# A change to a kernel

A Trainium2 kernel in raw Bass. Each change is traced through the code before it is run; then its result is given, and at the end why.

## The inputs

From the reference program:

~~~python
kernel_name = 'mk_xattn_ffn_d1_seqx_r4_72ed70'
~~~

The reference program's inputs, by name, type and shape:

~~~text
x: float32 [2, 1024, 256]
ctx_1024: float32 [2, 154, 256]
L0_xattn_Wq: float32 [256, 256]
L0_xattn_bq: float32 [256]
L0_xattn_Wkv: float32 [256, 512]
L0_xattn_bkv: float32 [512]
L0_xattn_Wo: float32 [256, 256]
L0_xattn_bo: float32 [256]
L0_ffn_Wg: float32 [256, 8]
L0_ffn_bg: float32 [8]
L0_ffn_W1: float32 [8, 256, 1024]
L0_ffn_b1: float32 [8, 1024]
L0_ffn_W2: float32 [8, 1024, 256]
L0_ffn_b2: float32 [8, 256]
~~~

## The kernel

This version passes the check below. Parts that the changes do not touch are left out, as marked.

~~~python
import math
from contextlib import ExitStack
import numpy as np
import concourse.bass as bass
from concourse import mybir
P = 128
B, NQ, NK, D = 2, 1024, 154, 256
H, DH = 16, 16
E, F = 8, 1024
NT = B * NQ // P
DC = D // P
HG = 4
G = H // HG
GK = HG * NK
PAIR = 2 * NK
FLAT = H * NK
NC = -(-FLAT // P)
NU = NC // 4
DV = DH + 1
FC = F // P
LIST = B * NQ + P
NBLK = (2 * B * NQ - E) // P + E
SPARE = NBLK - 2 * B * NQ // P
XROWS = E * LIST + SPARE * P
ROW = 2 * D + 8
BIASES = 2 + HG + 4
UNITS = E * 4
EPS = 1e-5
KINK = NQ - NK
SX, SW = 2.0**8, 2.0**8
SCALE = 1 / math.sqrt(DH)
SQ, SK = 2.0**6 * SCALE, 2.0**8
SCTX = 2.0**6
S_SCORE = 2.0**14
S_ROW = 2.0**6
S_P, S_V, S_H = 2.0**8, 2.0**8, 2.0**6
SLOPES = [2.0 ** (-8.0 * (h + 1) / H) for h in range(H)]
C_ID, C_KINK, C_MASK = 0, P, P + 2 * NK
C_SLOPE = C_MASK + 2 * NC
C_IOTA = C_SLOPE + G
C_BLK = C_IOTA + E
C_HALF = C_BLK + NBLK
C_MINUS = C_HALF + 1
C_SW = C_MINUS + 1
C_ROW = C_SW + 1
C_KPOS = C_ROW + HG
C_END = C_KPOS + NK
H_ID, H_TRI, H_ONE = 0, P, 2 * P
H_ROW, H_BV, H_BASE, H_END = 3 * P, 4 * P, 5 * P, 5 * P + E
def group_of_unit(v):
    return (min(4 * P * (v + 1), FLAT) - 1) // GK
def constants():
    c = np.zeros((P, C_END), np.float32)
# ... lines 54 to 58 left out
    for ch in range(NC):
        f = ch * P + np.arange(P)
        h = f // NK
        first = ch * P // NK
        c[:, C_MASK + 2 * ch] = (h == first) & (f < FLAT)
        c[:, C_MASK + 2 * ch + 1] = (h == first + 1) & (f < FLAT)
    for j in range(HG):
        for g in range(G):
# ... lines 67 to 69 left out
    c[:, C_IOTA:C_IOTA + E] = np.arange(E)
    c[:, C_BLK:C_BLK + NBLK] = np.arange(NBLK)
    c[:, C_HALF] = -0.5
    c[:, C_MINUS] = -1.0
# ... lines 74 to 85 left out
    ids[:, NT] = 2 * B * NQ + np.arange(P)
    return c, h, ids
def program(nc, x, ctx_in, wq, bq, wkv, bkv, wo, bo, wg, bg, w1, b1, w2, b2, c32_in, c16_in, ids_in, out):
    f32, f16, i32, u32 = mybir.dt.float32, mybir.dt.float16, mybir.dt.int32, mybir.dt.uint32
    ALU = mybir.AluOpType
    ACT = mybir.ActivationFunctionType
    AX = mybir.AxisListType
    ds = bass.ds
    xlist = nc.dram_tensor("xlist", [XROWS, ROW // 2], i32, kind="Internal").ap()
    out_rows = out.rearrange("b n d -> (b n) d")
    x_rows = x.rearrange("b n d -> (b n) d")
    with ExitStack() as ctx:
        def sb(name, shape, dt):
            return ctx.enter_context(nc.sbuf_tensor(name, shape, dt))
        def sem(name):
            return ctx.enter_context(nc.semaphore(name))
        c32 = sb("c32", [P, C_END], f32)
        c16 = sb("c16", [P, H_END], f16)
        ids = sb("ids", [P, NT + 1], i32)
        wts = sb("wts", [P, E, 4, 2048], f16)
        stage = sb("stage", [P, 2, 1024], f32)
        b1T = sb("b1T", [P, E * FC], f32)
        pad_rows = sb("pad_rows", [P, ROW], f16)
        sched_f = sb("sched_f", [P, 3, NBLK + 1], f32)
        sched_i = sb("sched_i", [1, 2, NBLK + 1], i32)
        cnt_f = sb("cnt_f", [P, 6, E], f32)
        cnt_i = sb("cnt_i", [P, 3, E], i32)
# ... lines 113 to 161 left out
        def borrow(e, words16):
            n = e - (E - 2)
            at[n] += words16
            assert at[n] <= 8192
            return wts[:, e, :, :].rearrange("p a k -> p (a k)")[:, at[n] - words16:at[n]]
        def scratch(words16):
            return borrow(E - 2, words16)
        def late(words16):
            return borrow(E - 1, words16)
        wqa = late(2 * DC * H * 32).rearrange("p (s c h d) -> p s c h d", s=2, c=DC, h=H)
        xn = late(2 * D).bitcast(f32)
# ... lines 173 to 191 left out
        ps = ctx.enter_context(nc.psum_tensor("ps", [P, 8, 512], f32))
# ... lines 193 to 199 left out
        S = {n: sem(n) for n in """c_in ctx_in w_in bias_in z_bias z_pad z_cum z_kbd z_set padid x_in0 x_in1 xb_in0 xb_in1 list_init
# ... lines 201 to 205 left out
            cum_d rk_ps ohr_d pos_d gates tail_d scat0 scat1
            cnt_ps sched sched_done n_done pads b2_in
            xt_in0 xt_in1 xt_in2 xt_in3 xT_ps_d xT_done h_ps_d h_done hh_hi hh_lo y_ps_d yb_d wa_d wb_d ex_d y_done added""".split()}
        s = type("Sems", (), S)
        def wait(eng, semaphore, value):
            if not isinstance(value, int) or value > 0:
                eng.wait_ge(semaphore, value)
        def wait_alone(eng, semaphore, value):
            if not isinstance(value, int):
                eng.wait_ge(semaphore, value).then_inc(s.apart, 1)
            elif value > 0:
                eng.wait_ge(semaphore, value)
        def per_tile(i, par, each):
            return each * (i // 2) if isinstance(i, int) else each // 2 * (i - par)
        def turns(turn, loop):
            for i in range(-3, 5):
                turn(i, i % 2)
            with loop(5, 11, 2) as i:
                turn(i, 1)
                turn(i + 1, 0)
            for i in range(11, NT + 3):
                turn(i, i % 2)
        def tile(t):
            return t if not isinstance(t, int) or 0 <= t < NT else None
        def stages(i):
            return [tile(i + n) for n in (3, 2, 1, 0, -1, -2, -3)]
        def upto(t):
            return min(max(t + 1, 0), NT) if isinstance(t, int) else t + 1
        def first_row(i, par):
            return (i % B) * NQ + (i // B) * P if isinstance(i, int) else par * NQ + (i - par) * (P // B)
        def weight_units(i):
            if not isinstance(i, int):
                return []
            return {-3: range(0, 4), -2: range(4, 8), -1: range(8, 12), 14: range(28, 30), 16: range(30, 32)}.get(
                i, range(12 + 2 * i, 14 + 2 * i) if 0 <= i < 5 else range(2 * i, 2 * i + 2) if 11 <= i < 14 else [])
        def units_at(i, slot):
            units = list(weight_units(i))
            return units[slot:slot + 1] if len(units) > 2 else units[slot // 2:slot // 2 + 1] if slot in (1, 3) else []
        def by_pool(u):
            return u >= 12 and u % 2 == 1
        def unit_place(u, lo):
            if u % 4 < 2:
                return wts[:, u // 4, lo, (u % 2) * 1024:(u % 2 + 1) * 1024].rearrange("p (c k) -> p c k", c=4)
            return wts[:, u // 4, 2 + u % 2, :].rearrange("p (c s d) -> p c s d", c=4, s=2)[:, :, lo, :]
        def staged(u):
            return stage[:, u % 2, :].rearrange("p (c k) -> p c k", c=4)
        def per_block(t, slot):
            return 16 * (t // 4) if isinstance(t, int) else 4 * (t - slot)
        def blocks(step, loop, first):
            for t in range(first, 3):
                step(t, t % 4)
            with loop(3, NBLK - 7, 4) as t:
                for n in range(4):
                    step(t + n, (3 + n) % 4)
            for t in range(NBLK - 4, NBLK):
                step(t, t % 4)
        block = ctx.enter_context(nc.Block())
        @block.sync
        def _(sp):
            sp.dma_start(c32[:], c32_in).then_inc(s.c_in, 16)
            sp.dma_start(ctx_main, ctx_in[:, 0:P, :].rearrange("b k d -> k b d")).then_inc(s.ctx_in, 16)
            sp.dma_start(ctx_tail, ctx_in[:, P:NK, :].rearrange("b k d -> k b d")).then_inc(s.ctx_in, 16)
            sp.dma_start(c16[:], c16_in).then_inc(s.c_in, 16)
            sp.dma_start(ids[:], ids_in).then_inc(s.c_in, 16)
            sp.dma_start(wkv_raw, wkv.rearrange("(c p) n -> p c n", p=P)).then_inc(s.w_in, 16)
            sp.dma_start(wq_raw, wq.rearrange("(c p) n -> p c n", p=P)).then_inc(s.w_in, 16)
            sp.dma_start(wo_raw, wo.rearrange("(c p) n -> p c n", p=P)).then_inc(s.w_in, 16)
            sp.dma_start(wg_raw, wg.rearrange("(c p) n -> p c n", p=P)).then_inc(s.w_in, 16)
            sp.dma_start(bvf[0:1, :], bkv[D:2 * D].rearrange("(o n) -> o n", o=1)).then_inc(s.bias_in, 16)
            sp.dma_start(b1_raw, b1.rearrange("e (c p) -> (e c) p", p=P)).then_inc(s.bias_in, 16)
            sp.wait_ge(s.z_bias, 1)
            with nc.allow_non_contiguous_dma(reason="bias columns"):
                for j in range(HG):
                    part = slice(32 * j, 32 * j + DH)
                    sp.dma_start(kbias[part, :], bkv[0:D].rearrange("(g j d) -> j d g", j=HG, d=DH)[j]).then_inc(s.bias_in, 16)
            sp.dma_start(bq_bc, bq.rearrange("(o n) -> o n", o=1).to_broadcast([P, D])).then_inc(s.bias_in, 16)
            sp.dma_start(bk_bc, bkv[0:D].rearrange("(o n) -> o n", o=1).to_broadcast([P, D])).then_inc(s.bias_in, 16)
            sp.dma_start(bo_bc[:], bo.rearrange("(o n) -> o n", o=1).to_broadcast([P, D])).then_inc(s.bias_in, 16)
            sp.dma_start(bg_bc[:], bg.rearrange("(o n) -> o n", o=1).to_broadcast([P, E])).then_inc(s.bias_in, 16)
            def load_a(i, par):
                wait_alone(sp, s.xn_done, i - 1)
                sp.dma_start(xa[:, par, :], x_rows[ds(first_row(i, par), P), :]).then_inc(S[f"x_in{par}"], 16)
            def store(i, par):
                wait_alone(sp, s.x2_done, i + 1)
                sp.dma_start(out_rows[ds(first_row(i, par), P), :], xb[:, par, :]).then_inc(S[f"x2_out{par}"], 16)
            def load_b(i, par):
                wait_alone(sp, s.xn2_done, i - 1)
                wait_alone(sp, S[f"x2_out{par}"], per_tile(i, par, 16))
                sp.dma_start(xb[:, par, :], x_rows[ds(first_row(i, par), P), :]).then_inc(S[f"xb_in{par}"], 16)
            def load_w(u):
                e, n = u // 4, u % 2
                wait(sp, S[f"w_lo{n}"], u // 2)
                if u % 4 < 2:
                    sp.dma_start(stage[:, n, :], w1[e, n * P:(n + 1) * P, :]).then_inc(S[f"w_stage{n}"], 16)
                else:
                    sp.dma_start(stage[:, n, :].rearrange("p (c d) -> p c d", c=4),
                                 w2[e].rearrange("(c p) d -> p c d", p=P)[:, 4 * n:4 * n + 4, :]).then_inc(S[f"w_stage{n}"], 16)
# ... lines 303 to 308 left out
            def turn(i, par):
                f1, f2, sc, mt, b1, b2, b3 = stages(i)
                if isinstance(i, int) and i == 11:
                    for u in weight_units(i):
                        load_w(u)
                if tile(i + 4) is not None:
                    load_a(i + 4, par)
                if b2 is not None:
                    store(b2, par)
                if mt is not None:
                    load_b(mt, par)
                if isinstance(i, int):
                    for u in ([2, 3] if i == -3 else []) + list(weight_units(i + 1) if i != 10 else []):
                        load_w(u)
            turns(turn, sp.Fori)
            sp.wait_ge(s.scat0, 16 * NT)
            sp.wait_ge(s.scat1, 16 * NT)
            sp.wait_ge(s.list_init, 16 * SPARE)
            sp.wait_ge(s.n_done, 1)
            for e in range(E):
                n = sp.value_load(cnt_i[0:1, 0, e:e + 1], min_val=0, max_val=B * NQ)
                sp.dma_start(xlist[ds(n + e * LIST, P), :], pad_rows[:].bitcast(i32)).then_inc(s.pads, 16)
            sp.wait_ge(s.pads, 16 * E)
            sp.wait_ge(s.sched_done, 1)
            def load_block(t, slot):
                r = sp.value_load(sched_i[0:1, 0, ds(t, 1)], min_val=0, max_val=XROWS - P)
                wait_alone(sp, s.xT_ps_d, t - 3)
                wait_alone(sp, s.ex_d, t - 3)
                sp.dma_start(block_rows[slot].bitcast(i32), xlist[ds(r, P), :]).then_inc(S[f"xt_in{slot}"], 16)
            blocks(lambda t, slot: load_block(t + 4, slot) if not isinstance(t, int) or t + 4 < NBLK else None, sp.Fori, -4)
            sp.wait_ge(s.added, 16 * NBLK)
        @block.gpsimd
        def _(pool):
            pool.memset(kbias[:], 0.0).then_inc(s.z_bias, 1)
            pool.memset(pad_rows[:], 0.0).then_inc(s.z_pad, 1)
            pool.memset(cum[:], 0.0).then_inc(s.z_cum, 1)
            pool.wait_ge(s.c_in, 48)
            pool.wait_ge(s.z_pad, 1)
            pool.tensor_copy(pad_rows[:, 2 * D:2 * D + 2].bitcast(i32), ids[:, NT:NT + 1]).then_inc(s.padid, 1)
            def rstd(i, rs, done, ve_sem):
                pool.wait_ge(ve_sem, i + 1)
                pool.tensor_tensor(rs[:, 1:2], rs[:, 0:1], c32[:, C_HALF:C_HALF + 1], ALU.pow).then_inc(done, 1)
            def scale_w(u):
                pool.wait_ge(s.w_stage1, 16 * (u // 2 + 1))
                pool.tensor_tensor(stage[:, 1, :], stage[:, 1, :], c32[:, C_SW:C_SW + 1].to_broadcast([P, 1024]), ALU.mult).then_inc(s.w_scaled, 1)
            def split_w_lo(u):
                pool.wait_ge(s.w_hi, u + 1)
                pool.tensor_tensor(unit_place(u, 1), staged(u), unit_place(u, 0), ALU.subtract).then_inc(s.w_lo1, 1)
            def weights_of(i, q):
                words = rows[:, q, 2 * D:ROW]
                z, zsum = e8[:, 1:2], small[:, 1:2]
                wait_alone(pool, s.e8_d, i + 1)
                pool.tensor_scalar(small[:, 2:3], zsum, 1e-8, 1.0, ALU.mult, ALU.add).then_inc(s.gates, 1)
                pool.wait_ge(s.gates, 4 * i + 1)
                pool.tensor_tensor(small[:, 3:4], small[:, 2:3], z, ALU.add).then_inc(s.gates, 1)
# ... lines 364 to 367 left out
                pool.tensor_copy(words[:, 2:4].bitcast(f32), mi[:, 0:1]).then_inc(s.tail_d, 1)
                pool.tensor_copy(words[:, 0:2].bitcast(i32), ids[:, ds(i, 1)]).then_inc(s.tail_d, 1)
                pool.wait_ge(s.gates, 4 * i + 4)
                pool.tensor_tensor(words[:, 4:6].bitcast(f32), small[:, 4:5], words[:, 6:8].bitcast(f32), ALU.subtract).then_inc(s.tail_d, 1)
            def dispatch(i, q):
                wait_alone(pool, s.xs_lo, i + 1)
                wait_alone(pool, s.tail_d, 3 * (i + 1))
                wait_alone(pool, s.pos_d, i + 1)
                for c in range(2):
                    pool.indirect_dma_start(
                        out=xlist, out_offset=bass.IndirectOffsetOnAxis(ap=pos[:, q, c:c + 1], axis=0),
                        in_=rows[:, q, :].bitcast(i32), in_offset=None).then_inc(S[f"scat{q}"], 16)
# ... lines 380 to 389 left out
                if b3 is not None:
                    weights_of(b3, 1 - par)
                if f1 is not None:
                    rstd(f1, rs1, s.rstd1, s.ve1_d)
                if b2 is not None:
                    pool.wait_ge(s.xs_hi, b2 + 1)
                    pool.tensor_tensor(rows[:, par, D:2 * D], xn2[:], rows[:, par, 0:D], ALU.subtract).then_inc(s.xs_lo, 1)
                for u in units:
                    split_w_lo(u)
                if b3 is not None:
                    dispatch(b3, 1 - par)
            pool.wait_ge(s.bias_in, 16 * BIASES)
            turns(turn, pool.Fori)
            pool.wait_ge(s.s_ps, G * NT)
            for e in range(E):
                pool.dma_start(b2bc[:, e * D:(e + 1) * D], b2[e:e + 1, :].to_broadcast([P, D])).then_inc(s.b2_in, 16)
            pool.wait_ge(s.x2_out0, 8 * NT)
            pool.wait_ge(s.x2_out1, 8 * NT)
            def add_block(t, slot):
                wait_alone(pool, s.y_done, t + 1)
                wait_alone(pool, s.added, 16 * t)
                pool.indirect_dma_start(
                    out=out_rows, out_offset=bass.IndirectOffsetOnAxis(ap=row_id[:, slot:slot + 1], axis=0),
                    in_=ysb[slot % 2][:], in_offset=None, bounds_check=B * NQ - 1, oob_is_err=False,
                    compute_op=ALU.add).then_inc(s.added, 16)
            blocks(add_block, pool.Fori, 0)
            pool.wait_ge(s.added, 16 * NBLK)
        @block.scalar
        def _(act):
            act.wait_ge(s.z_kbd, 1)
            for b in range(B):
                for g in range(G):
                    n = b * G + g
                    act.wait_ge(s.k_row, n + 1)
                    for j in range(HG):
                        part = slice(32 * j, 32 * j + 32)
                        last = nc.scalar.copy(kbd[part, 0, b, g, j * NK:(j + 1) * NK], k32[n % 2][part, :])
                    last.then_inc(s.k_hi, 1)
            def split_w_hi(u):
                if by_pool(u):
                    act.wait_ge(s.w_scaled, (u - 12) // 2 + 1)
                else:
                    act.wait_ge(S[f"w_stage{u % 2}"], 16 * (u // 2 + 1))
                if u == UNITS - 4:
                    act.wait_ge(s.q_ps, NT)
                if u == UNITS - 2:
                    act.wait_ge(s.m_done, NU * NT)
                nc.scalar.activation(unit_place(u, 0), staged(u), ACT.Copy, scale=1.0 if by_pool(u) else SW).then_inc(s.w_hi, 1)
            def pt_hi(i, v, par):
                act.wait_ge(s.t_ps, i * NU + v + 1)
                wait(act, s.m_done, (i - 1) * NU + v + 1)
                nc.scalar.copy(pt[:, v, 0, :], pt_ps[(v + par) % 2]).then_inc(s.pt_hi, 1)
            def exps(i, g):
                act.wait_ge(s.nb_d, i * G + g + 1)
                wait(act, s.t_ps, (i - 1) * NU + min((g + 1) * GK - 1, FLAT - 1) // 512 + 1)
                for j in range(HG):
                    last = nc.scalar.activation(probs[:, (g * HG + j) * NK:(g * HG + j + 1) * NK],
                                                score_ps[g % 2][:, j // 2, (j % 2) * NK:(j % 2 + 1) * NK],
                                                ACT.Exp, bias=nb[:, g, j:j + 1], scale=1.0 / S_SCORE)
                last.then_inc(s.p_done, 1)
            def turn(i, par):
# ... lines 451 to 455 left out
                for slot in range(5):
# ... lines 457 to 464 left out
                        exps(sc, slot - 1)
                    if b1 is not None and slot == 2:
                        act.wait_ge(s.oT_ps, b1 + 1)
                        wait(act, s.pr_ps, b1)
                        nc.scalar.copy(oT[:, 0, :], misc[:, 0:D]).then_inc(s.oT_hi, 1)
                    if b3 is not None and slot == 2:
                        act.wait_ge(s.nm_d, b3 + 1)
                        wait(act, s.tail_d, 3 * b3)
                        nc.scalar.activation(e8[:], m8[:], ACT.Exp, bias=small[:, 0:1], accum_out=small[:, 1:2]).then_inc(s.e8_d, 1)
                    if f2 is not None and slot == 3:
                        act.wait_ge(s.xnT_ps, f2 + 1)
                        wait(act, s.q_ps, f2)
                        nc.scalar.copy(xnT[:, 0, :], misc[:, 0:D]).then_inc(s.xnT_hi, 1)
                    if b2 is not None and slot == 3:
                        act.wait_ge(s.xn2_done, b2 + 1)
                        wait(act, S[f"scat{par}"], per_tile(b2, par, 32))
                        nc.scalar.copy(rows[:, par, 0:D], xn2[:]).then_inc(s.xs_hi, 1)
            turns(turn, act.Fori)
            act.wait_ge(s.sched_done, 1)
            act.wait_ge(s.b1T_done, 1)
            act.wait_ge(s.o_norm, NT)
            def copy_rows(t, par):
                act.wait_ge(s.xT_ps_d, t + 1)
                wait(act, s.h_ps_d, 2 * (t - 1))
                nc.scalar.copy(xT[par], xT_ps[par]).then_inc(s.xT_done, 1)
            def gelu_block(t, par):
                e = act.value_load(sched_i[0:1, 1, ds(t, 1)], min_val=0, max_val=E - 1)
                for m in range(2):
                    act.wait_ge(s.h_ps_d, 2 * t + m + 1)
                    wait(act, s.hh_lo, 2 * (t - 1))
                    for f in range(4):
                        c = 4 * m + f
                        last = nc.scalar.activation(h32[par][:, c * P:(c + 1) * P], h_ps[par][m][:, f * P:(f + 1) * P],
                                                    ACT.Gelu_apprx_tanh, bias=b1T[:, ds(e * FC + c, 1)], scale=1.0 / (SX * SW))
                    last.then_inc(s.h_done, 1)
            def step(t, slot):
                if not isinstance(t, int) or t + 2 < NBLK:
                    copy_rows(t + 2, slot % 2)
                if not isinstance(t, int) or 0 <= t + 1 < NBLK:
                    gelu_block(t + 1, 1 - slot % 2)
            blocks(step, act.Fori, -2)
        @block.vector
        def _(dve):
            def split(dst, src, scale, inc=None):
                dve.tensor_scalar(dst(0), src, scale, None, ALU.mult).then_inc(s.wsplit_hi, 1)
                count[0] += 1
                dve.wait_ge(s.wsplit_hi, count[0])
                dve.scalar_tensor_tensor(out=dst(1), in0=src, scalar=scale, in1=dst(0), op0=ALU.mult,
                                         op1=ALU.subtract).then_inc(s.wsplit, 1)
            count = [0]
            dve.memset(kbd[:].bitcast(u32), 0).then_inc(s.z_kbd, 1)
            dve.memset(wka.bitcast(u32), 0).then_inc(s.z_set, 1)
            dve.memset(wqa.bitcast(u32), 0).then_inc(s.z_set, 1)
            dve.memset(probs[:, FLAT:NC * P], 0.0).then_inc(s.z_set, 1)
            dve.wait_ge(s.z_set, 3)
            dve.wait_ge(s.w_in, 64)
            for c in range(DC):
                split(lambda w: wka[:, w, c, :, 0:DH], wkv_raw[:, c, 0:D].rearrange("p (h d) -> p h d", h=H), SW)
            for c in range(DC):
                split(lambda w: wva[:, w, c, :], wkv_raw[:, c, D:2 * D], SW)
            dve.wait_ge(s.ctxT_ps, 1)
            for c in range(DC):
                for b in range(B):
                    src = ps[:, 2 * c + b, 0:NK].unsqueeze(1).to_broadcast([P, 2, NK])
                    split(lambda w: ctxT[:, w, c, b, :].rearrange("p (r k) -> p r k", r=2), src, SCTX)
            dve.wait_ge(s.bias_in, 16 * BIASES)
            for n in range(DC + 1):
                src = wkv_raw[:, n, 0:D] if n < DC else bk_bc
                dve.tensor_tensor(prod, src, bq_bc, ALU.mult).then_inc(s.k_fold, 1)
                dve.wait_ge(s.k_fold, 2 * n + 1)
                dve.tensor_reduce(rec[:], prod.rearrange("p (h d) -> p h d", h=H), AX.X, ALU.add).then_inc(s.k_fold, 1)
                dve.wait_ge(s.k_fold, 2 * n + 2)
                if n < DC:
                    split(lambda w: wka[:, w, n, :, DH], rec[:], S_ROW * SCALE * SW / SK)
                    dve.wait_ge(s.wsplit, count[0])
            dve.tensor_tensor(prod[:, 0:H].rearrange("p (g j) -> p g j", g=G), rec[:].rearrange("p (g j) -> p g j", g=G),
# ... lines 541 to 546 left out
            dve.scalar_tensor_tensor(out=kbias[:], in0=fold[:], scalar=S_ROW * SCALE, in1=kbias[:], op0=ALU.mult,
                                     op1=ALU.add).then_inc(s.k_fold, 1)
            split(lambda w: bvr[0:1, w * D:(w + 1) * D], bvf[0:1, :], 2.0**7)
            for c in range(DC):
                split(lambda w: wqa[:, w, c, :, 0:DH], wq_raw[:, c, :].rearrange("p (h d) -> p h d", h=H), SW)
            split(lambda w: wos[:, w, :, :], wo_raw, SW)
            split(lambda w: wgs[:, w, :, :], wg_raw, SW)
            dve.wait_ge(s.b1T_ps, 1)
            dve.tensor_copy(b1T[:], o_ps[:, 0:E * FC]).then_inc(s.b1T_done, 1)
            dve.wait_ge(s.k_fold, 2 * DC + 6)
            def k_affine(n):
                b, g = n // G, n % G
                dve.wait_ge(s.k_ps, n + 1)
                wait(dve, s.k_lo, n - 1)
                wait(dve, s.k_hi, n - 1)
                dve.tensor_scalar(k32[n % 2], k_bank[n % 2][:, 0:NK], SK / (SCTX * SW), kbias[:, g:g + 1], ALU.mult, ALU.add).then_inc(s.k_aff, 1)
                dve.wait_ge(s.k_aff, n + 1)
                dve.scalar_tensor_tensor(out=k32[n % 2], in0=c32[:, C_KPOS:C_KPOS + NK], scalar=c32[:, C_SLOPE + g:C_SLOPE + g + 1],
                                         in1=k32[n % 2], op0=ALU.mult, op1=ALU.add).then_inc(s.k_row, 1)
            def k_low(n):
                b, g = n // G, n % G
                dve.wait_ge(s.k_hi, n + 1)
                for j in range(HG):
                    part, cols = slice(32 * j, 32 * j + 32), slice(j * NK, (j + 1) * NK)
                    last = dve.tensor_tensor(kbd[part, 1, b, g, cols], k32[n % 2][part, :], kbd[part, 0, b, g, cols], ALU.subtract)
                last.then_inc(s.k_lo, 1)
# ... lines 573 to 594 left out
            def pt_lo(i, v, par):
                dve.wait_ge(s.pt_hi, i * NU + v + 1)
                dve.tensor_tensor(pt[:, v, 1, :], pt_ps[(v + par) % 2], pt[:, v, 0, :], ALU.subtract).then_inc(s.pt_lo, 1)
            def split_w_lo(i, slot):
                for u in units_at(i, slot):
                    if not by_pool(u):
                        dve.wait_ge(s.w_hi, u + 1)
                        dve.scalar_tensor_tensor(out=unit_place(u, 1), in0=staged(u), scalar=SW, in1=unit_place(u, 0),
                                                 op0=ALU.mult, op1=ALU.subtract).then_inc(S[f"w_lo{u % 2}"], 1)
            def maxima(i, g):
                two_banks = score_ps[g % 2]
                dve.wait_ge(s.s_ps, i * G + g + 1)
                if isinstance(i, int) and i >= NT - 4:
                    tail = i // 2 - (NT // 2 - 2)
                    for j in range(HG):
                        cols = two_banks[:, j // 2, (j % 2) * NK:(j % 2 + 1) * NK]
                        dve.scalar_tensor_tensor(out=cols, in0=c32[:, C_KINK + tail * NK:C_KINK + (tail + 1) * NK],
                                                 scalar=2.0 * SLOPES[g * HG + j] * S_SCORE, in1=cols,
                                                 op0=ALU.mult, op1=ALU.add).then_inc(s.kink, 1)
                    dve.wait_ge(s.kink, ((i - (NT - 4)) * G + g + 1) * HG)
                dve.tensor_reduce(mx[:, g, :], two_banks[:, :, 0:PAIR].rearrange("p a (j k) -> p a j k", j=2), AX.X, ALU.max).then_inc(s.mx_d, 1)
            def exp_bias(i, g):
                dve.wait_ge(s.mx_d, i * G + g + 1)
                dve.tensor_scalar(nb[:, g, :], mx[:, g, :], -1.0 / S_SCORE, math.log(S_P), ALU.mult, ALU.add).then_inc(s.nb_d, 1)
            def turn(i, par):
# ... lines 620 to 649 left out
                if b3 is not None:
                    wait_alone(dve, s.lg_d, b3 + 1)
                    wait_alone(dve, s.e8_d, b3)
                    dve.max(m8[:], lg[:]).then_inc(s.m8_d, 1)
                if b1 is not None:
                    dve.wait_ge(s.rec_d, b1 + 1)
# ... lines 656 to 714 left out
                if b3 is not None:
                    dve.wait_ge(s.ohr_d, b3 + 1)
                    wait(dve, S[f"scat{p1}"], per_tile(b3, p1, 32))
                    with nc.allow_low_precision(reason="whole numbers below 2^24"):
                        dve.tensor_reduce(pos[:, p1, :], ohr[:], AX.X, ALU.add).then_inc(s.pos_d, 1)
                if sc is not None:
# ... lines 721 to 734 left out
            dve.wait_ge(s.z_cum, 1)
            turns(turn, dve.Fori)
            n_sched = [0]
            def then(ins):
                n_sched[0] += 1
                ins.then_inc(s.sched, 1)
                dve.wait_ge(s.sched, n_sched[0])
# ... lines 742 to 745 left out
            then(dve.tensor_copy(cnt_i[:, 1, :], cnt_f[:, 0, :]))
            then(dve.tensor_single_scalar(cnt_i[:, 2, :], cnt_i[:, 1, :], 7, ALU.arith_shift_right))
            then(dve.tensor_copy(cnt_f[:, 1, :], cnt_i[:, 2, :]))
            src = 1
            for n, step in enumerate((1, 2, 4)):
                then(dve.tensor_copy(cnt_f[:, 2 + n, 0:step], cnt_f[:, src, 0:step]))
                then(dve.tensor_tensor(cnt_f[:, 2 + n, step:E], cnt_f[:, src, step:E], cnt_f[:, src, 0:E - step], ALU.add))
                src = 2 + n
            blk = c32[:, C_BLK:C_BLK + NBLK]
            before, expert, start = (sched_f[:, n, 0:NBLK] for n in range(3))
            for e in range(E):
                if e == 0:
                    then(dve.tensor_scalar(expert, blk, cnt_f[:, 4, e:e + 1], None, ALU.is_ge))
                    then(dve.tensor_scalar(start, expert, cnt_f[:, 1, e:e + 1], None, ALU.mult))
                else:
                    then(dve.tensor_scalar(before, blk, cnt_f[:, 4, e:e + 1], None, ALU.is_ge))
                    then(dve.tensor_tensor(expert, expert, before, ALU.add))
                    then(dve.scalar_tensor_tensor(out=start, in0=before, scalar=cnt_f[:, 1, e:e + 1], in1=start, op0=ALU.mult, op1=ALU.add))
            then(dve.tensor_tensor(before, blk, start, ALU.subtract))
            then(dve.tensor_scalar(before, before, float(P), None, ALU.mult))
            then(dve.scalar_tensor_tensor(out=start, in0=expert, scalar=float(LIST), in1=before, op0=ALU.mult, op1=ALU.add))
            then(dve.tensor_scalar(before, expert, float(E - 1), None, ALU.min))
            then(dve.tensor_copy(sched_i[0:1, 0, 0:NBLK], start[0:1, :]))
            dve.tensor_copy(sched_i[0:1, 1, 0:NBLK], before[0:1, :]).then_inc(s.sched_done, 1)
            dve.wait_ge(s.b2_in, 16 * E)
            def split_h(t, m, par):
                cols = slice(m * 512, (m + 1) * 512)
                dve.wait_ge(s.h_done, 2 * t + m + 1)
                wait(dve, s.y_ps_d, t - 1)
                dve.tensor_scalar(hh[par][:, 0, cols], h32[par][:, cols], S_H, None, ALU.mult).then_inc(s.hh_hi, 1)
                dve.wait_ge(s.hh_hi, 2 * t + m + 1)
                dve.scalar_tensor_tensor(out=hh[par][:, 1, cols], in0=h32[par][:, cols], scalar=S_H, in1=hh[par][:, 0, cols],
                                         op0=ALU.mult, op1=ALU.subtract).then_inc(s.hh_lo, 1)
            def extract(t, slot):
                dve.wait_ge(S[f"xt_in{slot}"], per_block(t, slot) + 16)
                wait(dve, s.y_done, t - 3)
                dve.scalar_tensor_tensor(out=wsel[:, slot, 0:1], in0=pay[slot][:, 1:2], scalar=sched_f[:, 1, ds(t, 1)],
                                         in1=pay[slot][:, 2:3], op0=ALU.is_equal, op1=ALU.mult).then_inc(s.wa_d, 1)
                wait(dve, s.added, 16 * (t - 3))
                dve.tensor_copy(row_id[:, slot:slot + 1], pay[slot][:, 0:1].bitcast(i32)).then_inc(s.wb_d, 1)
                dve.wait_ge(s.wa_d, t + 1)
                dve.tensor_tensor(wsel[:, slot, 1:2], wsel[:, slot, 0:1], pay[slot][:, 3:4], ALU.add).then_inc(s.ex_d, 1)
            def weigh(t, slot):
                e = dve.value_load(sched_i[0:1, 1, ds(t, 1)], min_val=0, max_val=E - 1)
                par = slot % 2
                dve.wait_ge(s.y_ps_d, t + 1)
                wait(dve, s.added, 16 * (t - 1))
                dve.scalar_tensor_tensor(out=ysb[par][:], in0=y_ps[par][:, 0:D], scalar=1.0 / (S_H * SW), in1=b2bc[:, ds(e * D, D)],
                                         op0=ALU.mult, op1=ALU.add).then_inc(s.yb_d, 1)
                dve.wait_ge(s.yb_d, 2 * t + 1)
                dve.scalar_tensor_tensor(out=ysb[par][:], in0=y_ps[par][:, D:2 * D], scalar=1.0 / (S_H * SW), in1=ysb[par][:],
                                         op0=ALU.mult, op1=ALU.add).then_inc(s.yb_d, 1)
                dve.wait_ge(s.yb_d, 2 * t + 2)
                dve.wait_ge(s.ex_d, t + 1)
                dve.tensor_scalar(ysb[par][:], ysb[par][:], wsel[:, slot, 1:2], None, ALU.mult).then_inc(s.y_done, 1)
            def step(t, slot):
                ahead = not isinstance(t, int) or 0 <= t + 1 < NBLK
                if ahead:
                    split_h(t + 1, 0, 1 - slot % 2)
                if not isinstance(t, int) or t + 2 < NBLK:
                    extract(t + 2, (slot + 2) % 4)
                if not isinstance(t, int) or t >= 0:
                    weigh(t, slot)
                if ahead:
                    split_h(t + 1, 1, 1 - slot % 2)
            blocks(step, dve.Fori, -2)
        @block.tensor
        def _(pe):
            def mm(out_, lhsT, rhs, start, stop, skip=False):
                return nc.tensor.matmul(out_, lhsT, rhs, start=start, stop=stop, skip_group_check=skip)
            THREE = ((0, 0), (0, 1), (1, 0))
            pe.wait_ge(s.c_in, 48)
            pe.wait_ge(s.ctx_in, 32)
            for c in range(DC):
                for b in range(B):
                    cols = slice(c * P, (c + 1) * P)
                    nc.tensor.transpose(ps[:, 2 * c + b, 0:P], ctx_main[:, b, cols], ident)
                    last = nc.tensor.transpose(ps[:, 2 * c + b, P:NK], ctx_tail[:, b, cols], ident[0:NK - P, 0:NK - P])
            last.then_inc(s.ctxT_ps, 1)
            pe.wait_ge(s.bias_in, 16 * BIASES)
            nc.tensor.transpose(o_ps[:, 0:E * FC], b1_raw, ident[0:E * FC, 0:E * FC]).then_inc(s.b1T_ps, 1)
            pe.wait_ge(s.wsplit, 10)
            for b in range(B):
                for g in range(G):
                    n = b * G + g
                    dst = k_bank[n % 2]
                    wait(pe, s.k_aff, n - 1)
                    for c in range(DC):
                        for a, z in THREE:
                            last = mm(dst[:, 0:NK], wka[:, a, c, g * HG:(g + 1) * HG, :].rearrange("p h d -> p (h d)"),
                                      ctxT[:, z, c, b, 0:NK], c == 0 and (a, z) == (0, 0), c == 1 and (a, z) == (1, 0))
                    last.then_inc(s.k_ps, 1)
            pe.wait_ge(s.wsplit, 11)
            for b in range(B):
                wait(pe, s.v_done, 2 * b)
                for ch in range(NC):
                    k0, h0 = ch * P % NK, ch * P // NK
                    o = (ch % (NC // 2)) * 32
                    bank = ps[:, 2 * (ch // (NC // 2)), :]
                    for o, w in ((o, 32),) if h0 + 1 < H else ((o, DH), (o + DH, DH)):
                        for c in range(DC):
                            for a, z in THREE:
# ... lines 848 to 853 left out
            def transposes(i, v, par):
                pe.wait_ge(s.p_done, i * G + group_of_unit(v) + 1)
                wait(pe, s.pt_lo, i * NU + v - 1)
                for n in range(4):
                    c = 4 * v + n
                    last = nc.tensor.transpose(pt_ps[(v + par) % 2][:, n * P:(n + 1) * P], probs[:, c * P:(c + 1) * P], ident)
                last.then_inc(s.t_ps, 1)
            def scores(i, g, par):
                pe.wait_ge(s.q_lo, i + 1)
                wait(pe, s.p_done, i * G + g - 1)
                for n in range(2):
                    for a, z in THREE:
                        last = mm(score_ps[g % 2][:, n, 0:PAIR], qs[:, par, a, g * P:(g + 1) * P],
                                  kbd[:, z, par, g, n * PAIR:(n + 1) * PAIR], (a, z) == (0, 0), (a, z) == (1, 0))
                last.then_inc(s.s_ps, 1)
            def mix(i, v, par):
# ... lines 870 to 872 left out
                for n in range(4):
                    c = 4 * v + n
                    h0 = c * P // NK
                    two = (c * P + P - 1) // NK > h0 and h0 + 1 < H
                    w = 2 * DV if two else DV
                    for a, z in THREE:
                        last = mm(o_ps[:, h0 * DV:h0 * DV + w], pt[:, v, a, n * P:(n + 1) * P],
# ... lines 880 to 882 left out
            def turn(i, par):
# ... lines 884 to 891 left out
                wait(pe, s.x2_done, upto(i - 2))
                if isinstance(i, int):
                    wait(pe, s.q_lo, min(i + 2, NT))
                if b3 is not None:
                    pe.wait_ge(s.x2T_done, b3 + 1)
# ... lines 897 to 905 left out
                if b1 is not None:
                    pe.wait_ge(s.o_norm, b1 + 1)
                    wait(pe, s.lg_d, b3 + 1 if b3 is not None else 0)
                    for c in range(DC):
                        last = nc.tensor.transpose(misc[:, c * P:(c + 1) * P], o32[:, c * P:(c + 1) * P], ident)
# ... lines 911 to 955 left out
                if b3 is not None:
                    wait(pe, s.ohr_d, b3 + 1)
                if b1 is not None or b2 is not None:
                    wait(pe, s.q_lo, upto(i + 2))
                if b2 is not None:
# ... lines 961 to 975 left out
            pe.wait_ge(s.z_cum, 1)
            turns(turn, pe.Fori)
            pe.wait_ge(s.cum_d, NT)
            mm(misc[:, 0:E], one16, cum[:, 0, :], True, True).then_inc(s.cnt_ps, 1)
            pe.wait_ge(s.sched_done, 1)
            def turn_rows(t, slot):
                pe.wait_ge(S[f"xt_in{slot}"], per_block(t, slot) + 16)
                wait(pe, s.xT_done, t - 1)
                for n in range(4):
                    last = nc.tensor.transpose(xT_ps[slot % 2][:, n * P:(n + 1) * P], xt[slot][:, n * P:(n + 1) * P], ident16)
                last.then_inc(s.xT_ps_d, 1)
            def up(t, f, w1e, par):
                m = f // 4
                if f == 0:
                    pe.wait_ge(s.xT_done, t + 1)
                    wait(pe, s.h_done, 2 * (t - 1))
                for c in range(DC):
                    for a, z in THREE:
                        last = mm(h_ps[par][m][:, (f % 4) * P:(f % 4 + 1) * P], w1e[:, a, c * F + f * P:c * F + (f + 1) * P],
                                  xT[par][:, (2 * z + c) * P:(2 * z + c + 1) * P],
                                  c == 0 and (a, z) == (0, 0), c == 1 and (a, z) == (1, 0))
                if f % 4 == 3:
                    last.then_inc(s.h_ps_d, 1)
            def down(t, c, w2e, par):
                if c == 0:
                    wait(pe, s.yb_d, 2 * (t - 1))
                if c % 4 == 0:
                    pe.wait_ge(s.hh_lo, 2 * t + c // 4 + 1)
                mm(y_ps[par], hh[par][:, 0, c * P:(c + 1) * P], w2e[:, 2 * c * D:2 * (c + 1) * D], c == 0, False)
                last = mm(y_ps[par][:, 0:D], hh[par][:, 1, c * P:(c + 1) * P], w2e[:, 2 * c * D:(2 * c + 1) * D], False, c == FC - 1)
                if c == FC - 1:
                    last.then_inc(s.y_ps_d, 1)
            pe.wait_ge(s.w_lo0, UNITS // 2)
            pe.wait_ge(s.w_lo1, UNITS // 2)
            def step(t, slot):
                if not isinstance(t, int) or t + 2 < NBLK:
                    turn_rows(t + 2, (slot + 2) % 4)
                ahead = not isinstance(t, int) or 0 <= t + 1 < NBLK
                here = not isinstance(t, int) or t >= 0
                if ahead:
                    e1 = pe.value_load(sched_i[0:1, 1, ds(t + 1, 1)], min_val=0, max_val=E - 1)
                    w1e = wts[:, ds(e1, 1), 0:2, :].rearrange("p o a k -> p (o a) k")
                if here:
                    e2 = pe.value_load(sched_i[0:1, 1, ds(t, 1)], min_val=0, max_val=E - 1)
                    w2e = wts[:, ds(e2, 1), 2:4, :].rearrange("p o a k -> p (o a k)")
                for f in range(FC):
                    if ahead:
                        up(t + 1, f, w1e, 1 - slot % 2)
                    if here:
                        down(t, f, w2e, slot % 2)
            blocks(step, pe.Fori, -2)
_NAMES = ["x", "ctx_1024", "L0_xattn_Wq", "L0_xattn_bq", "L0_xattn_Wkv", "L0_xattn_bkv", "L0_xattn_Wo", "L0_xattn_bo",
          "L0_ffn_Wg", "L0_ffn_bg", "L0_ffn_W1", "L0_ffn_b1", "L0_ffn_W2", "L0_ffn_b2"]
def kernel(**inputs):
    import concourse.bacc as bacc
    from concourse.bass_utils import run_bass_kernel_spmd
    nc = bacc.Bacc("TRN2", target_bir_lowering=False, num_devices=1)
    arrays, args = {}, []
    c32, c16, ids = constants()
    for name, a in [(n, np.ascontiguousarray(inputs[n])) for n in _NAMES] + [("c32", c32), ("c16", c16), ("ids", ids)]:
        arrays[f"in_{name}"] = a
        args.append(nc.dram_tensor(f"in_{name}", a.shape, mybir.dt.from_np(a.dtype), kind="ExternalInput").ap())
    args.append(nc.dram_tensor("out_0", (B, NQ, D), mybir.dt.float32, kind="ExternalOutput").ap())
    program(nc, *args)
    result = run_bass_kernel_spmd(nc, [arrays], core_ids=[0])
    return result.results[0]["out_0"]
~~~

## The check

Each version is built for the chip and then run in the instruction-level simulator with its race detector on. The run must end, and the outputs must be finite and agree with the reference within bounds. A version can fail by a data race, a semaphore race, a deadlock, NaN or inf, wrong values, a read of memory that it has not written, or a refusal by the build. The simulator fills memory that was never written with NaN and refuses most reads of bytes that still belong to an earlier tile. The race detector takes semaphore waits and drains, with what follows from them, as order. Queue order serves between TensorE's matmuls and transposes, except in the row-tile case below; on another engine it does not order a compute instruction's write after an earlier compute instruction's read, whatever the distance. It also counts as data races, when nothing orders them, two engines on one PSUM bank and 32-partition quadrant, reads included; two matmuls from different row tiles of one tiling mode into one bank and quadrant; and two Pool instructions in which different Q7 cores both read or both write the same 16 partitions, the cores being counted from each operand's start partition. A wait on an engine's compute instruction covers its earlier compute instructions. Most reads of SBUF or PSUM bytes last written under another tensor's name are refused, padding included.

## Change 1, to the kernel above

~~~diff
--- before.py
+++ after.py
@@ -251,14 +251,21 @@
             return stage[:, u % 2, :].rearrange("p (c k) -> p c k", c=4)
         def per_block(t, slot):
             return 16 * (t // 4) if isinstance(t, int) else 4 * (t - slot)
-        def blocks(step, loop, first):
-            for t in range(first, 3):
-                step(t, t % 4)
-            with loop(3, NBLK - 7, 4) as t:
-                for n in range(4):
-                    step(t + n, (3 + n) % 4)
-            for t in range(NBLK - 4, NBLK):
-                step(t, t % 4)
+        def experts(eng, t, n):
+            first = max(t, 0) if isinstance(t, int) else t
+            n = min(t + n, NBLK) - first if isinstance(t, int) else n
+            _, values = nc.values_load_multi_w_load_instructions(sched_i[0:1, 1, ds(first, n)], engines=[eng.engine],
+                                                                 min_val=0, max_val=E - 1)
+            return [None] * (first - t if isinstance(t, int) else 0) + list(values)
+        def blocks(step, eng, first, ahead=None):
+            def group(t, n, slot):
+                known = None if ahead is None else experts(eng, t, n + ahead)
+                for k in range(n):
+                    step(t + k, (slot + k) % 4, *([] if ahead is None else [known[k:]]))
+            group(first, 3 - first, first % 4)
+            with eng.Fori(3, NBLK - 7, 4) as t:
+                group(t, 4, 3)
+            group(NBLK - 4, 4, 3)
         block = ctx.enter_context(nc.Block())
         @block.sync
         def _(sp):
@@ -335,7 +342,7 @@
                 wait_alone(sp, s.xT_ps_d, t - 3)
                 wait_alone(sp, s.ex_d, t - 3)
                 sp.dma_start(block_rows[slot].bitcast(i32), xlist[ds(r, P), :]).then_inc(S[f"xt_in{slot}"], 16)
-            blocks(lambda t, slot: load_block(t + 4, slot) if not isinstance(t, int) or t + 4 < NBLK else None, sp.Fori, -4)
+            blocks(lambda t, slot: load_block(t + 4, slot) if not isinstance(t, int) or t + 4 < NBLK else None, sp, -4)
             sp.wait_ge(s.added, 16 * NBLK)
         @block.gpsimd
         def _(pool):
@@ -412,7 +419,7 @@
                     out=out_rows, out_offset=bass.IndirectOffsetOnAxis(ap=row_id[:, slot:slot + 1], axis=0),
                     in_=ysb[slot % 2][:], in_offset=None, bounds_check=B * NQ - 1, oob_is_err=False,
                     compute_op=ALU.add).then_inc(s.added, 16)
-            blocks(add_block, pool.Fori, 0)
+            blocks(add_block, pool, 0)
             pool.wait_ge(s.added, 16 * NBLK)
         @block.scalar
         def _(act):
@@ -487,8 +494,7 @@
                 act.wait_ge(s.xT_ps_d, t + 1)
                 wait(act, s.h_ps_d, 2 * (t - 1))
                 nc.scalar.copy(xT[par], xT_ps[par]).then_inc(s.xT_done, 1)
-            def gelu_block(t, par):
-                e = act.value_load(sched_i[0:1, 1, ds(t, 1)], min_val=0, max_val=E - 1)
+            def gelu_block(t, e, par):
                 for m in range(2):
                     act.wait_ge(s.h_ps_d, 2 * t + m + 1)
                     wait(act, s.hh_lo, 2 * (t - 1))
@@ -497,12 +503,12 @@
                         last = nc.scalar.activation(h32[par][:, c * P:(c + 1) * P], h_ps[par][m][:, f * P:(f + 1) * P],
                                                     ACT.Gelu_apprx_tanh, bias=b1T[:, ds(e * FC + c, 1)], scale=1.0 / (SX * SW))
                     last.then_inc(s.h_done, 1)
-            def step(t, slot):
+            def step(t, slot, e):
                 if not isinstance(t, int) or t + 2 < NBLK:
                     copy_rows(t + 2, slot % 2)
                 if not isinstance(t, int) or 0 <= t + 1 < NBLK:
-                    gelu_block(t + 1, 1 - slot % 2)
-            blocks(step, act.Fori, -2)
+                    gelu_block(t + 1, e[1], 1 - slot % 2)
+            blocks(step, act, -2, 1)
         @block.vector
         def _(dve):
             def split(dst, src, scale, inc=None):
@@ -785,8 +791,7 @@
                 dve.tensor_copy(row_id[:, slot:slot + 1], pay[slot][:, 0:1].bitcast(i32)).then_inc(s.wb_d, 1)
                 dve.wait_ge(s.wa_d, t + 1)
                 dve.tensor_tensor(wsel[:, slot, 1:2], wsel[:, slot, 0:1], pay[slot][:, 3:4], ALU.add).then_inc(s.ex_d, 1)
-            def weigh(t, slot):
-                e = dve.value_load(sched_i[0:1, 1, ds(t, 1)], min_val=0, max_val=E - 1)
+            def weigh(t, e, slot):
                 par = slot % 2
                 dve.wait_ge(s.y_ps_d, t + 1)
                 wait(dve, s.added, 16 * (t - 1))
@@ -798,17 +803,17 @@
                 dve.wait_ge(s.yb_d, 2 * t + 2)
                 dve.wait_ge(s.ex_d, t + 1)
                 dve.tensor_scalar(ysb[par][:], ysb[par][:], wsel[:, slot, 1:2], None, ALU.mult).then_inc(s.y_done, 1)
-            def step(t, slot):
+            def step(t, slot, e):
                 ahead = not isinstance(t, int) or 0 <= t + 1 < NBLK
                 if ahead:
                     split_h(t + 1, 0, 1 - slot % 2)
                 if not isinstance(t, int) or t + 2 < NBLK:
                     extract(t + 2, (slot + 2) % 4)
                 if not isinstance(t, int) or t >= 0:
-                    weigh(t, slot)
+                    weigh(t, e[0], slot)
                 if ahead:
                     split_h(t + 1, 1, 1 - slot % 2)
-            blocks(step, dve.Fori, -2)
+            blocks(step, dve, -2, 0)
         @block.tensor
         def _(pe):
             def mm(out_, lhsT, rhs, start, stop, skip=False):
@@ -1007,23 +1012,21 @@
                     last.then_inc(s.y_ps_d, 1)
             pe.wait_ge(s.w_lo0, UNITS // 2)
             pe.wait_ge(s.w_lo1, UNITS // 2)
-            def step(t, slot):
+            def step(t, slot, e):
                 if not isinstance(t, int) or t + 2 < NBLK:
                     turn_rows(t + 2, (slot + 2) % 4)
                 ahead = not isinstance(t, int) or 0 <= t + 1 < NBLK
                 here = not isinstance(t, int) or t >= 0
                 if ahead:
-                    e1 = pe.value_load(sched_i[0:1, 1, ds(t + 1, 1)], min_val=0, max_val=E - 1)
-                    w1e = wts[:, ds(e1, 1), 0:2, :].rearrange("p o a k -> p (o a) k")
+                    w1e = wts[:, ds(e[1], 1), 0:2, :].rearrange("p o a k -> p (o a) k")
                 if here:
-                    e2 = pe.value_load(sched_i[0:1, 1, ds(t, 1)], min_val=0, max_val=E - 1)
-                    w2e = wts[:, ds(e2, 1), 2:4, :].rearrange("p o a k -> p (o a k)")
+                    w2e = wts[:, ds(e[0], 1), 2:4, :].rearrange("p o a k -> p (o a k)")
                 for f in range(FC):
                     if ahead:
                         up(t + 1, f, w1e, 1 - slot % 2)
                     if here:
                         down(t, f, w2e, slot % 2)
-            blocks(step, pe.Fori, -2)
+            blocks(step, pe, -2, 1)
 _NAMES = ["x", "ctx_1024", "L0_xattn_Wq", "L0_xattn_bq", "L0_xattn_Wkv", "L0_xattn_bkv", "L0_xattn_Wo", "L0_xattn_bo",
           "L0_ffn_Wg", "L0_ffn_bg", "L0_ffn_W1", "L0_ffn_b1", "L0_ffn_W2", "L0_ffn_b2"]
 def kernel(**inputs):
~~~

### Trace

**Step 1. The diff by hunk.**
- Helpers: `experts` is new and reads `sched_i[0:1, 1, ds(first, n)]` into registers of one engine. `blocks` now takes the engine, runs groups, and loads at the head of each group when `ahead` is given.
- sync and gpsimd: call `blocks(..., sp, -4)` and `blocks(add_block, pool, 0)` without `ahead`.
- scalar: `gelu_block` takes `e`; its `value_load` is removed; `blocks(step, act, -2, 1)`.
- vector: `weigh` takes `e`; its `value_load` is removed; `blocks(step, dve, -2, 0)`.
- tensor: two `value_load` calls are removed; `e[1]` and `e[0]` are used; `blocks(step, pe, -2, 1)`.
No semaphore, PSUM bank or tile is altered.

**Step 2. Does the regrouping visit the same blocks and slots?** NBLK = (4096 − 8)//128 + 8 = 31 + 8 = 39. The head group is `group(first, 3 - first, first % 4)`: for first = −2 it has five steps −2..2 with slots 2,3,0,1,2, equal to t % 4. For sync, first = −4 gives seven steps −4..2 with slots 0..3,0,1,2. For Pool, first = 0 gives 0..2. The loop runs 3 to below 32 by 4: t = 3, 7, ..., 31, with slots 3,0,1,2. The tail is t = 35..38, and 35 % 4 = 3, so slots are 3,0,1,2. All agree with the old code. Sync and Pool get `known = None` and no third argument, so their two-argument callables fit. Closed.

**Step 3. Are the list positions right on Activation and TensorE (`ahead` = 1)?** Head: t = −2, n = 6; `first` = 0; n becomes min(4, 39) − 0 = 4. The list is two None, then v0..v3. At step −1, k = 1, `e[1]` is known[2] = v0, for block 0. At step 2, k = 4, `e[1]` is known[5] = v3 and `e[0]` is v2. At step −2 `t + 1` is −1, so neither branch uses `e`. At step −1 TensorE has `here` false, so the None at `e[0]` is not touched.
Middle: t = 7 loads 5 values, v7..v11. Step 10 uses `e[1]` = v11. Tail: t = 35, n = min(40, 39) − 35 = 4, v35..v38. Step 38 has a one-element list, but `0 <= t + 1 < NBLK` is false for 39, so `e[1]` is not indexed. Correct.

**Step 4. The positions on VectorE (`ahead` = 0).** Head: n = 5, then min(3, 39) − 0 = 3; the list is None, None, v0, v1, v2. Step 0 is k = 2, `e[0]` = v0. Step 2 has v2. The loop loads four and step t+3 uses the fourth; the tail loads v35..v38. Correct.

**Step 5. Bounds of the grouped read.** `sched_i` is `[1, 2, NBLK + 1]`, 40 columns, and columns 0..38 of row 1 are written by `dve.tensor_copy(sched_i[0:1, 1, 0:NBLK], before[0:1, :])`. The largest loop read is 31..35 with n = 5. The tail ends at 38. No unwritten column is named.

**Step 6. Who orders the new read on Activation and TensorE?** Activation executes `act.wait_ge(s.sched_done, 1)` before `blocks`, and TensorE executes `pe.wait_ge(s.sched_done, 1)` before its `blocks`. `sched_done` is raised by the copy that writes row 1. These two early loads are ordered, since that wait stands above the head group and row 1 is written only once.

**Step 7. Who orders it on VectorE?** The writer is VectorE itself:
`dve.tensor_copy(sched_i[0:1, 1, 0:NBLK], before[0:1, :]).then_inc(s.sched_done, 1)`.
This copy is not wrapped in `then`, so no wait on `s.sched` follows it. The next printed line is `dve.wait_ge(s.b2_in, 16 * E)`. Then the functions are defined and `blocks(step, dve, -2, 0)` opens with `experts(dve, -2, 5)`, which reads `sched_i[0:1, 1, 0:3]` before any step runs.

Question: does `b2_in` carry the copy? It is raised by Pool's DMAs into `b2bc`, issued after `pool.wait_ge(s.s_ps, G * NT)`. `s_ps` comes from TensorE's score matmuls inside `turns`. Pool waits there on nothing raised after `sched_done`, so 128 in `b2_in` can be reached before the copy has been issued at all. It gives no order.

**Step 8. Was the old read ordered by something the move left behind?** In the old code the first VectorE load was in `weigh(0, 0)`, at step 0. Step −1 had already run `split_h(0, 0, ...)`, with `dve.wait_ge(s.h_done, 1)`. `h_done` comes from Activation, which had passed `act.wait_ge(s.sched_done, 1)` before its blocks. So the old load sat behind a chain copy → `sched_done` → Activation → `h_done` → VectorE. Also `extract` at step −2 waits for `xt_in0`, whose DMA follows `sp.wait_ge(s.sched_done, 1)`. The new head load stands in front of all these waits.

**Step 9. Can queue order serve instead?** The load is taken by the sequencer into a register, while the copy is an engine instruction. The Trainium skill's PSUM page says the sequencer waits only for earlier engine instructions to be dispatched, not completed; its VectorE page adds that the drain between instructions does not make a same-engine read after write safe. The preceding `then(...)` waits cover row 0 and `before`, not this last copy. So bytes of row 1, columns 0..2, are written and read with nothing between them. On an actual early read the register may hold unwritten data, giving a wrong expert for `b2bc` in blocks 0..2; the missing order is present on every schedule. Whether the multi-value loader adds a drain of its own cannot be seen from the code.

**Step 10. Other places.** Later VectorE loads at t = 3 and beyond follow `h_done` waits and are ordered. Up to five values per engine live across a group; the register count is not shown. `extract` reads `sched_f[:, 1, ...]`, with `xt_in` waits before it as earlier. The removed per-block loads carried no semaphore waits of their own, so none goes missing with them.

**Step 11. Weighing.** Indexing, slots and bounds hold. The one fault is the VectorE head load of `sched_i` row 1, hoisted above every wait that follows `sched_done`, against the un-waited copy that writes it. It is met on every schedule before any block is computed. A data race is the forecast; a read of unwritten memory or a refusal over registers is the lesser alternative.

Verdict before the run: it fails with a data race (chance of passing: 8 in 100).

### Result

The version failed with a data race.

~~~text
RaceCondition: Single-core race (core 0)
READ(sched_i) without proper synchronization with prior op WRITE(sched_i) which is DVE instruction #813, but this READ is only synchronized with DVE instructions through #812.
Prior Instruction I-4297 : DVE TensorCopy wait:S[sched]>=38 out=[dt.int32@sched_i_set+40:[[80, 1], [1, 39]]] in=[dt.float32@sched_f_set:[[120, 1], [1, 39]]]  update:S[sched_done]++1
Current Instruction I-4302 : DVE TensorLoad wait:S[b2_in]>=128 out=[R[DVE_tmp_load_sched_i_4299], R[DVE_tmp_load_sched_i_4300], R[DVE_tmp_load_sched_i_4301]] in=[dt.int32@sched_i_set+40:[[80, 1], [1, 3]]] 
Prior Instruction Traceback:
  File 
~~~

## Trying a fix

Step 7 found this: WRITE #813 is the row-1 `tensor_copy` raising `sched_done`; the three-register `TensorLoad` is the head load `experts(dve, -2, 5)`, waiting only on `b2_in` at 128. VectorE needs its own wait on `sched_done` before `blocks`, as Activation and TensorE have.

~~~diff
--- before.py
+++ after.py
@@ -774,4 +774,5 @@
             then(dve.tensor_copy(sched_i[0:1, 0, 0:NBLK], start[0:1, :]))
             dve.tensor_copy(sched_i[0:1, 1, 0:NBLK], before[0:1, :]).then_inc(s.sched_done, 1)
+            dve.wait_ge(s.sched_done, 1)
             dve.wait_ge(s.b2_in, 16 * E)
             def split_h(t, m, par):
~~~

The wait is reached only after the row-1 copy has completed, so the head load and every later VectorE load follow the write. The copy waits on nothing behind the new line, so no deadlock arises, and `sched_done` is raised once, to 1. The grouped loads on the other engines already stand behind that wait. What remains is a second fault that the race hid, such as in the dynamic loads inside the loop; that seems unlikely. Chance of passing: 92 in 100.

The patched version passed the check.

The run confirms that the added wait ends the reported race, and it showed no second fault; the patched version was not run on a chip. The patch cures the fault and keeps the whole change; the same wait would serve anywhere after the copy and before `blocks(step, dve, -2, 0)`. The forecast's "The wait is reached only after the row-1 copy has completed" is false: it may be reached earlier, and is passed only then.

## Why change 1 failed

The deciding rule, that queue order does not make a VectorE read after write safe, comes from the VectorE page of the Trainium skill. Before the change, `extract(0, 0)` with its `xt_in0` wait and `split_h(0, 0, ...)` with its `h_done` wait stood before the first load, and both follow `sched_done`. A chip could load stale expert numbers and pick wrong `b2bc` columns for blocks 0 to 2; not run.

The trace in hindsight. The forecast of the trace was right. Steps 7 and 8 decided it, and both hold: step 7 found the copy outside `then` and `b2_in` unrelated to it, and step 8 found the chains that the hoist left behind.

Step 7 rests partly on left-out lines of Pool and of the turns. The doubt in step 9 about a drain in the loader is settled: none ordered this read. The register doubt of step 10 is settled for the build, since the patched version passed with the same loads.

To carry over. When a read, such as a register load, is moved ahead of waits, list the waits it used to stand behind and check that a wait, direct or through other engines, or a drain before its new place covers the last write of those bytes, even when the same engine wrote them.
